# A change to a kernel

A Trainium2 kernel in Tile for eight cores. Each change is traced through the code before it is run; then its result is given, and at the end why.

## The inputs

From the reference program:

~~~python
kernel_name = 'mk_adaln_d2_jaxref_r8_3ee3b4'
~~~

The reference program's inputs, by name, type and shape, before any split over the cores:

~~~text
L0_attn_x: bfloat16 [1, 2048, 256]
L0_attn_Wq: bfloat16 [256, 256]
L0_attn_bq: bfloat16 [256]
L0_attn_Wk: bfloat16 [256, 256]
L0_attn_bk: bfloat16 [256]
L0_attn_Wv: bfloat16 [256, 256]
L0_attn_bv: bfloat16 [256]
L0_ffn_router_w: bfloat16 [8, 256]
L0_ffn_gate_w: bfloat16 [8, 256, 176]
L0_ffn_up_w: bfloat16 [8, 256, 176]
L0_ffn_down_w: bfloat16 [8, 176, 256]
L0_ffn_s_gate_w: bfloat16 [256, 352]
L0_ffn_s_gate_b: bfloat16 [352]
L0_ffn_s_up_w: bfloat16 [256, 352]
L0_ffn_s_up_b: bfloat16 [352]
L0_ffn_s_down_w: bfloat16 [352, 256]
L0_ffn_s_down_b: bfloat16 [256]
L0_c: bfloat16 [1, 256]
L0_wmod: bfloat16 [256, 1536]
L1_attn_A_l: bfloat16 [32, 32]
L1_attn_r_l: bfloat16 [1]
L1_attn_B_l: bfloat16 [32, 32]
L1_attn_C_l: bfloat16 [32, 32]
L1_ffn_weight: bfloat16 [256, 256]
L1_ffn_bias: bfloat16 [256]
L1_c: bfloat16 [1, 256]
L1_wmod: bfloat16 [256, 1536]
~~~

## The kernel

This version passes the check below. Parts that the changes do not touch are left out, as marked.

~~~python
import numpy as np
import concourse.bass as bass
import concourse.tile as tile
from concourse import mybir
F32 = mybir.dt.float32
BF = mybir.dt.bfloat16
ALU = mybir.AluOpType
ACT = mybir.ActivationFunctionType
AX = mybir.AxisListType
ET = mybir.EngineType
LIMIT = float((4 * 64) ** 2)
P = 128
CORES = [list(range(8))]
def input_shard_spec():
    return {"L0_attn_x": (None, ("core_a", "core_b", "hbm"), None)}
class K:
    def __init__(self, tc, ins, outs):
        self.tc, self.nc, self.ins, self.out = tc, tc.nc, ins, outs[0]
    def early_loads(self):
        nc, ins, w = self.nc, self.ins, self.w
        warm = w.tile([P, 1], F32, name="warm")
        nc.vector.memset(warm[:], 0.0)
        self.xt = w.tile([P, 2, 256], BF, name="xt")
        nc.sync.dma_start(out=self.xt[:], in_=ins["L0_attn_x"][0].rearrange("(s p) f -> p s f", p=P))
        self.wmod = [w.tile([P, 2, 1536], BF, name=f"wmod{l}") for l in range(2)]
        self.wm = [ins[f"L{l}_wmod"].rearrange("(k p) f -> p k f", p=P) for l in range(2)]
        self.c = [w.tile([P, 2], BF, name=f"c{l}") for l in range(2)]
# ... lines 28 to 30 left out
        def wload(name, key):
            t = w.tile([P, 2, 256], BF, name=name)
            nc.sync.dma_start(out=t[:], in_=ins[key].rearrange("(k p) f -> p k f", p=P))
            return t
        def col(key):
            t = w.tile([P, 2], BF, name=key + "_c")
            nc.sync.dma_start(out=t[:], in_=ins[key].rearrange("(k p) -> p k", p=P))
            return t
# ... lines 39 to 42 left out
        self.mhalf = w.tile([P, 2], F32, name="mhalf")
        nc.gpsimd.memset(self.mhalf[:], -0.5)
        self.ones = w.tile([P, P], BF, name="ones")
        nc.gpsimd.memset(self.ones[:], 1.0)
        self.idb = w.tile([P, P], BF, name="idb")
        nc.gpsimd.affine_select(out=self.idb[:], in_=self.ones[:], pattern=[[1, P]], compare_op=ALU.is_equal, fill=0.0, base=0, channel_multiplier=-1)
        junk = self.op.tile([P, 512], F32, tag="O", name="junk")
        for _ in range(34):
            nc.tensor.matmul(out=junk[:, 0:128], lhsT=self.ones[:], rhs=self.ones[:], start=True, stop=True)
        d = w.tile([P, 2, 4], BF, name="m4d")
        nc.gpsimd.affine_select(out=d[:], in_=self.ones[:, 0:8].rearrange("p (a i) -> p a i", a=2), pattern=[[-64, 2], [-16, 4]], compare_op=ALU.is_ge, fill=0.0, base=0, channel_multiplier=1)
        e = w.tile([P, 2, 4], BF, name="m4e")
        nc.gpsimd.affine_select(out=e[:], in_=d[:], pattern=[[64, 2], [16, 4]], compare_op=ALU.is_ge, fill=0.0, base=15, channel_multiplier=-1)
        m4 = w.tile([P, 4], BF, name="m4s")
        nc.gpsimd.tensor_tensor(out=m4[:], in0=e[:, 0, :], in1=e[:, 1, :], op=ALU.add)
        self.m4 = w.tile([P, 4, P], BF, name="m4")
        nc.vector.tensor_copy(out=self.m4[:], in_=m4[:].unsqueeze(2).to_broadcast([P, 4, P]))
        self.vk = w.tile([P, 2, 273], BF, name="vk")
        nc.gpsimd.memset(self.vk[:], 1.0)
        self.vmine = self.vk[:, :, 0:272].rearrange("p t (h d) -> p t h d", h=16)
        hd = w.tile([P, 8], BF, name="hd0")
        nc.gpsimd.affine_select(out=hd[:], in_=self.ones[:, 0:8], pattern=[[-16, 8]], compare_op=ALU.is_ge, fill=0.0, base=0, channel_multiplier=1)
        self.heads = w.tile([P, 8], BF, name="heads")
        nc.gpsimd.affine_select(out=self.heads[:], in_=hd[:], pattern=[[16, 8]], compare_op=ALU.is_ge, fill=0.0, base=15, channel_multiplier=-1)
        self.bkb, self.bqb = bk, bq
    def mid_loads(self):
        nc, ins, w = self.nc, self.ins, self.w
        nc.sync.dma_start(out=self.wmod[0][:, :, 512:1536], in_=self.wm[0][:, :, 512:1536])
        self.bv_r = self.row("L0_attn_bv")
        nc.sync.dma_start(out=self.c[1][:], in_=ins["L1_c"][0].rearrange("(k p) -> p k", p=P))
        self.rw = w.tile([8, 256], BF, name="rw")
        nc.sync.dma_start(out=self.rw[:], in_=ins["L0_ffn_router_w"][:, :])
    def row(self, key, n=256):
        t = self.w.tile([P, n], BF, name=key + "_r")
        self.nc.sync.dma_start(out=t[:], in_=self.ins[key].rearrange("(o f) -> o f", o=1).to_broadcast([P, n]))
        return t
    def late_loads(self):
        nc, ins, w = self.nc, self.ins, self.w
# ... lines 81 to 83 left out
        self.abc = w.tile([32, 3, 32], BF, name="abc")
# ... lines 85 to 87 left out
        self.fw = w.tile([P, 2, 256], BF, name="fw")
# ... lines 89 to 95 left out
        self.sel = w.tile([8, 11, P], BF, name="sel")
# ... lines 97 to 100 left out
        self.flag = w.tile([P, 1], F32, name="flag")
# ... lines 102 to 106 left out
        gw = ins["L0_ffn_gate_w"].rearrange("e (k p) i -> p k e i", p=P)
        uw = ins["L0_ffn_up_w"].rearrange("e (k p) i -> p k e i", p=P)
# ... lines 109 to 111 left out
    def dw_load(self):
        nc, ins = self.nc, self.ins
        nc.sync.dma_start(out=self.dw[:, 0:11, :], in_=ins["L0_ffn_down_w"].rearrange("e i f -> (e i) f").rearrange("(c p) f -> p c f", p=P))
        sd = ins["L0_ffn_s_down_w"]
        nc.sync.dma_start(out=self.dw[:, 11:13, :], in_=sd[0:256, :].rearrange("(c p) f -> p c f", p=P))
        nc.sync.dma_start(out=self.dw[0:96, 13, :], in_=sd[256:352, :])
    def pads(self):
        nc, w = self.nc, self.w
        self.gw = w.tile([P, 2, 1792], BF, name="gw")
        self.uw = w.tile([P, 2, 1792], BF, name="uw")
        self.dw = w.tile([P, 14, 256], BF, name="dw")
        self.sb = w.tile([P, 2, 384], BF, name="sbias")
# ... lines 124 to 127 left out
        self.idf = w.tile([P, P], F32, name="idf")
        nc.gpsimd.tensor_copy(out=self.idf[:], in_=self.idb[:])
        self.cb = [w.tile([P, 14, P], BF, name=f"cb{T}") for T in range(2)]
        for T in range(2):
            nc.gpsimd.memset(self.cb[T][:, 11:14, :], 0.5)
    def mod_prep(self, l):
        nc, w = self.nc, self.w
        c = self.c[l]
        th = w.tile([P, 2], F32, name=f"mt{l}")
        nc.scalar.activation(out=th[:], in_=c[:], func=ACT.Tanh, scale=0.5)
        nc.gpsimd.tensor_scalar(out=th[:], in0=th[:], scalar1=1.0, scalar2=0.5, op0=ALU.add, op1=ALU.mult)
        s = w.tile([P, 2], F32, name=f"ms{l}")
        nc.gpsimd.tensor_tensor(out=s[:], in0=th[:], in1=c[:], op=ALU.mult)
        hl = w.tile([P, 2, 2], BF, name=f"mhl{l}")
        nc.gpsimd.tensor_copy(out=hl[:, :, 0], in_=s[:])
        nc.gpsimd.tensor_tensor(out=hl[:, :, 1], in0=s[:], in1=hl[:, :, 0], op=ALU.subtract)
        return hl
    def mod_cols(self, l, hl, blocks, name):
        nc, w = self.nc, self.w
        n = len(blocks)
        ps = self.misc([P, n, 2, 2], F32)
# ... lines 149 to 153 left out
        o = w.tile([P, n, 2], F32, name=name)
# ... lines 155 to 157 left out
    def mod_bcast(self, l, hl):
        nc, w = self.nc, self.w
        hb = w.tile([P, 2, 2, P], BF, name=f"mhb{l}")
        nc.gpsimd.tensor_copy(out=hb[:], in_=hl[:].unsqueeze(3).to_broadcast([P, 2, 2, P]))
        return hb
    def mod_row(self, l, hb, b, nm, lo=True):
        nc, w = self.nc, self.w
        ps = self.misc([P, 256], F32)
        o = w.tile([P, 256], F32, name=nm)
        self.rows[nm] = o
# ... lines 168 to 177 left out
    def clamp_gate(self, t, name):
        nc, w = self.nc, self.w
        s = w.tile(list(t.shape), F32, name=name + "_s")
        nc.vector.tensor_scalar(out=s[:], in0=t, scalar1=0.0, scalar2=2.0, op0=ALU.is_ge, op1=ALU.mult)
        m = w.tile(list(t.shape), F32, name=name + "_m")
        nc.vector.scalar_tensor_tensor(out=m[:], in0=t, scalar=-1.0, in1=t, op0=ALU.mult, op1=ALU.max)
        nc.vector.tensor_scalar(out=m[:], in0=m[:], scalar1=0.25, scalar2=None, op0=ALU.max)
        o = w.tile(list(t.shape), F32, name=name)
        nc.vector.scalar_tensor_tensor(out=o[:], in0=s[:], scalar=-1.0, in1=m[:], op0=ALU.add, op1=ALU.mult)
        return o
    def stats(self, tiles, tag):
        nc, s = self.nc, self.s
        n = len(tiles)
        st = s.tile([P, n, 6], F32, tag=tag + "st", name=tag + "st")
        mv = s.tile([P, n, 2], F32, tag=tag + "mv", name=tag + "mv")
        for i in range(n):
            nc.vector.bn_stats(out=st[:, i, :], in_=tiles[i])
            nc.vector.bn_aggr(out=mv[:, i, :], in_=st[:, i, :])
        return mv, self.rstd(mv, n, tag)
    def rstd(self, mv, n, tag):
        nc, s = self.nc, self.s
        rs = s.tile([P, n], F32, tag=tag + "rs", name=tag + "rs")
        ve = s.tile([P, n], F32, tag=tag + "ve", name=tag + "ve")
        nc.vector.tensor_scalar(out=ve[:], in0=mv[:, :, 1], scalar1=1e-5, scalar2=None, op0=ALU.add)
        nc.gpsimd.tensor_tensor(out=rs[:], in0=ve[:], in1=self.mhalf[:, 0:n], op=ALU.pow)
        return rs
    def norm(self, out, in_, mv, rs, i):
        self.nc.vector.tensor_scalar(out=out, in0=in_, scalar1=mv[:, i, 0:1], scalar2=rs[:, i:i + 1], op0=ALU.subtract, op1=ALU.mult)
    def misc(self, shape, dt):
        return self.mp.tile(shape, dt, tag="m", name="misc")
    def big(self, shape, dt):
        return self.sp.tile(shape, dt, tag="S", name="big")
    def prep(self):
        nc, s, w = self.nc, self.s, self.w
        self.xn = w.tile([P, 2, 256], BF, name="xn")
# ... lines 213 to 215 left out
        self.bk = w.tile([P, 2], F32, name="bkf")
        nc.gpsimd.tensor_copy(out=self.bk[:], in_=self.bkb[:])
        self.bq = w.tile([P, 2], F32, name="bqf")
# ... lines 219 to 224 left out
        hT = w.tile([P, 2, 256], BF, name="hT")
        nc.vector.tensor_scalar(out=hT[:, 0, :], in0=pt[0][:], scalar1=m0c[:, 1, 0:1], scalar2=m0c[:, 0, 0:1], op0=ALU.mult, op1=ALU.add)
        nc.scalar.activation(out=hT[:, 1, :], in_=pt[1][:], func=ACT.Identity, scale=m0c[:, 1, 1:2], bias=m0c[:, 0, 1:2])
        self.kmine = w.tile([P, 2, 2, P], BF, name="kmine")
        qt = w.tile([P, 2, 256], BF, name="qt")
        self.Q = [[w.tile([P, 4, P], BF, name=f"Q{T}{c}") for c in range(2)] for T in range(2)]
        def proj(ps, wt, fo):
            for k in range(2):
                nc.tensor.matmul(out=ps, lhsT=wt[:, k, fo * P:(fo + 1) * P], rhs=hT[:, k, :], start=(k == 0), stop=(k == 1))
        def expand(eng, T, c):
            eng.tensor_tensor(out=self.Q[T][c][:], in0=qt[:, c, T * P:(T + 1) * P].unsqueeze(1).to_broadcast([P, 4, P]),
                              in1=self.m4[:], op=ALU.mult)
        pk = [self.misc([P, 256], F32) for _ in range(2)]
        pq = [self.op.tile([P, 512], F32, tag="O", name="pq") for _ in range(2)]
# ... lines 239 to 245 left out
        def values():
            for t in range(2):
                pv = self.misc([P, 256], F32)
                for k in range(2):
                    nc.tensor.matmul(out=pv[:], lhsT=hT[:, k, t * P:(t + 1) * P], rhs=self.wv[:, k, :], start=(k == 0), stop=(k == 1))
                nc.vector.tensor_copy(out=self.vmine[:, t, :, 0:16], in_=pv[:].rearrange("p (h d) -> p h d", d=16))
        def norms(t, out):
            sq = s.tile([P, 2, 256], BF, tag="sq", name="sq")
            nc.vector.tensor_tensor(out=sq[:] if t is qt else sq[:].rearrange("p c (j t) -> p j c t", j=2), in0=t[:], in1=t[:], op=ALU.mult)
            yield
            ps = self.misc([8, 2, 256], F32)
            for c in range(2):
                nc.tensor.matmul(out=ps[:, c, :], lhsT=self.heads[:], rhs=sq[:, c, :], start=True, stop=True)
            nc.vector.tensor_reduce(out=out, in_=ps[:], axis=AX.X, op=ALU.max)
        def rest():
# ... lines 261 to 271 left out
            self.qm = w.tile([8, 2], F32, name="qmax")
# ... lines 273 to 277 left out
        self.values, self.rest = values, rest
        return hl
    def exchange(self):
        nc, w, tc = self.nc, self.w, self.tc
        self.ek = w.tile([P, 8, 512], BF, name="ek")
        self.ev = w.tile([P, 8, 546], BF, name="ev")
        self.every = w.tile([32, 8, 256], BF, name="every")
        self.evo = [w.tile([P, 8, 256], BF, name=f"evo{T}") for T in range(2)]
        self.ccx = tc.collective(replica_groups=CORES, shared_outs=[self.ek[:], self.ev[:], self.every[:], self.evo[0][:], self.evo[1][:]], sems=5)
        cc = self.cc = self.ccx.__enter__()
        self.bcast(0, self.ek, self.kmine[:].rearrange("p j c t -> p (j c t)"))
        self.values()
    def own_slot(self):
        nc = self.nc
        nc.sync.dma_start(out=self.ek[:, bass.ds(self.pid, 1), :], in_=self.ek[:, 7:8, :])
        nc.sync.dma_start(out=self.ev[:, bass.ds(self.pid, 1), :], in_=self.ev[:, 7:8, :])
    def kv(self, slot, j):
        if slot < 0:
            return (lambda c: self.kmine[:, j, c, :]), (lambda h: self.vmine[:, j, h, :])
        kk = self.ek[:, slot, :].rearrange("p (j c t) -> p j c t", j=2, c=2)
        vv = self.ev[:, slot, :].rearrange("p (j d) -> p j d", j=2)[:, :, 0:272].rearrange("p j (h d) -> p j h d", h=16)
        return (lambda c: kk[:, j, c, :]), (lambda h: vv[:, j, h, :])
    def scores(self, st):
        nc, T, c = self.nc, st["T"], st["c"]
        kf, st["vf"] = self.kv(st["slot"], st["j"])
        S = st["S"] = self.sp.tile([P, 8, P], F32, tag="S", name="S")
        for n in (2, 4) if self.idle else (4,):
            for i in range(2):
                rows = slice(64 * i, 64 * i + 64)
                nc.tensor.matmul(out=S[:, 4 * i:4 * i + n, :], lhsT=kf(c)[rows], rhs=self.Q[T][c][rows, 0:n, :], start=True, stop=True, skip_group_check=True)
    def exp(self, st):
        pe = st["pe"] = self.s.tile([P, 8, P], BF, tag="pexp", name="pexp", bufs=4)
        self.nc.scalar.activation(out=pe[:], in_=st["S"][:], func=ACT.Exp, scale=0.25)
    def av(self, st):
        nc, T, c = self.nc, st["T"], st["c"]
        if st["first"]:
            self.O[T] = self.op.tile([P, 512], F32, tag="O", name="O")
        O = self.O[T][:, 0:272].rearrange("p (h d) -> p h d", h=16)
# ... lines 316 to 318 left out
        if st["last"]:
# ... lines 320 to 323 left out
            if c == 1 and st["done"] is not None:
                st["done"]()
    def pump(self):
        self.cols = 0
        for g in list(self.bg):
            if g[1] > 1:
                g[1] -= 1
                continue
            try:
                g[1] = next(g[0]) or 1
            except StopIteration:
                self.bg.remove(g)
        self.idle = self.cols < 200
    def attention(self, steps):
        n = len(steps)
        self.scores(steps[0])
        self.exp(steps[0])
        for i in range(n):
            if i == 20:
                self.bg.append([self.down_prep(), 1])
            if i == 3:
                next(self.late)
                self.late_loads()
            if i == 14:
                self.bg.append([self.bound(), 1])
            if i == self.late_at:
                self.bg.append([self.late, 1])
            nxt = steps[i + 1] if i + 1 < n else None
            if nxt:
                self.scores(nxt)
            if self.unsafe is not None and self.clean:
                self.guard([steps[i - 1]["pe"], steps[i]["pe"], nxt["S"]])
            if i > 0:
                self.av(steps[i - 1])
            self.pump()
            if nxt:
                self.exp(nxt)
        self.av(steps[-1])
    def bound(self):
        nc, s, w = self.nc, self.s, self.w
        km = s.tile([8, 2], F32, tag="km", name="km")
# ... lines 365 to 367 left out
        kx = s.tile([8, 1], F32, tag="kx", name="kx")
# ... lines 369 to 372 left out
        mx = s.tile([1, 1], F32, tag="kmx", name="kmx")
        nc.vector.tensor_reduce(out=mx[:], in_=px[:], axis=AX.X, op=ALU.max)
        flag = w.tile([1, 1], mybir.dt.int32, name="unsafe")
# ... lines 376 to 378 left out
    def guard(self, pending):
        nc, s, w, tc = self.nc, self.s, self.w, self.tc
        rv, self.unsafe = self.unsafe, None
        with tc.If(rv > 0):
            nc.vector.tensor_copy(out=self.ek[:, 7, :], in_=self.kmine[:].rearrange("p j c t -> p (j c t)"))
            nc.vector.tensor_copy(out=self.ev[:, 7, :], in_=self.vk[:].rearrange("p j d -> p (j d)"))
            mx = w.tile([P, 2, 2, 2, 4, P], BF, name="gmx")
            acc = s.tile([P, 2, 272], F32, tag="hid", name="gacc")
# ... lines 387 to 391 left out
            def fetch(n):
                kc = s.tile([P, 2, P], BF, tag="uc2", name="gkc")
                nc.gpsimd.tensor_copy(out=kc[:], in_=ek[:, bass.ds(n, 1), :].rearrange("p o (c t) -> p (o c) t", c=2))
                return kc
            def scores(kc, T, c, g):
                S = self.misc([P, 4, P], F32)
                rows = slice(64 * g, 64 * g + 64)
                nc.tensor.matmul(out=S[:], lhsT=kc[rows, c, :], rhs=self.Q[T][c][rows, :, :], start=True, stop=True)
                return S
            with tc.For_i(0, 16) as n:
                kc = fetch(n)
                for T, c, g in combos:
                    S = scores(kc, T, c, g)
                    nc.vector.tensor_tensor(out=mx[:, T, c, g], in0=S[:], in1=mx[:, T, c, g], op=ALU.max)
            for T, c, g in combos:
                row = s.tile([1, 4, P], BF, tag="sg4", name="grow")
# ... lines 408 to 411 left out
            with tc.For_i(0, 16) as n:
                kc = fetch(n)
                vc = s.tile([P, 16, 17], BF, tag="gvc", name="gvc", bufs=1)
                nc.gpsimd.tensor_copy(out=vc[:].rearrange("p h d -> p (h d)"), in_=ev[:, bass.ds(n, 1), 0:272].rearrange("p o d -> p (o d)"))
                for T, c, g in combos:
                    S = scores(kc, T, c, g)
                    pf = s.tile([P, 4, P], F32, tag="th4", name="gpf")
                    nc.vector.tensor_tensor(out=pf[:], in0=S[:], in1=mx[:, T, c, g], op=ALU.subtract)
                    pe = s.tile([P, 4, P], BF, tag="sg4", name="gpe")
# ... lines 421 to 427 left out
            for T in range(2):
                O = acc[:, T, :].rearrange("p (h d) -> p h d", h=16)
                rec = s.tile([P, 16], F32, tag="rec16", name="grec")
                nc.vector.reciprocal(out=rec[:], in_=O[:, :, 16])
                t = s.tile([P, 16, 16], F32, tag="att16", name="gatt")
# ... lines 433 to 445 left out
    def finish_half(self, T, c):
        nc, s, w = self.nc, self.s, self.w
        O = self.O[T][:, 0:272].rearrange("p (h d) -> p h d", h=16)
        if c != 1:
            self.x1[T] = w.tile([P, 256], F32, name=f"x1_{T}")
            self.st1[T] = w.tile([P, 1 if c is None else 2, 6], F32, name=f"st1_{T}")
        n = 16 if c is None else 8
        c = c or 0
        hs, fs = slice(8 * c, 8 * c + n), slice(P * c, P * c + 16 * n)
        rec = s.tile([P, n], F32, tag=f"rec{n}", name="rec")
        nc.vector.reciprocal(out=rec[:], in_=O[:, hs, 16])
        t = s.tile([P, n, 16], F32, tag=f"att{n}", name="att")
        nc.vector.tensor_tensor(out=t[:], in0=O[:, hs, 0:16], in1=rec[:].unsqueeze(2).to_broadcast([P, n, 16]), op=ALU.mult)
        x1 = self.x1[T]
        nc.vector.tensor_tensor(out=x1[:, fs], in0=t[:].rearrange("p h d -> p (h d)"), in1=self.ga0[:, fs], op=ALU.mult)
        nc.vector.tensor_tensor(out=x1[:, fs], in0=x1[:, fs], in1=self.base[T][:, fs], op=ALU.add)
        nc.vector.bn_stats(out=self.st1[T][:, c, :], in_=x1[:, fs])
    def ffn(self, T, tail):
        nc, s, w = self.nc, self.s, self.w
        x1 = self.x1[T]
        t = "tb"[tail]
        mv = s.tile([P, 1, 2], F32, tag="fmv", name="fmv")
        nc.vector.bn_aggr(out=mv[:, 0, :], in_=self.st1[T][:])
        rs = self.rstd(mv, 1, "f")
        xn = s.tile([P, 256], F32, tag="fxn", name="fxn")
        self.norm(xn[:], x1[:], mv, rs, 0)
        x1s = w.tile([P, 256], F32, name=f"x1s_{T}")
        nc.gpsimd.tensor_tensor(out=x1s[:], in0=x1[:], in1=self.R3[:], op=ALU.add)
        if tail:
            self.spin(10)
        else:
            yield 4
        pt = [self.misc([P, P], F32) for _ in range(2)]
        hf = s.tile([P, 2, P], F32, tag="hf", name="hf")
        hb = s.tile([P, 2, P], BF, tag="hb", name="hb")
# ... lines 481 to 483 left out
        for c in range(2):
            sc, bi = self.m0c2[:, 1, c:c + 1], self.m0c2[:, 0, c:c + 1]
            if tail and c == 1:
                nc.scalar.activation(out=hf[:, c, :], in_=pt[c][:], func=ACT.Identity, scale=sc, bias=bi)
            else:
                nc.vector.tensor_scalar(out=hf[:, c, :], in0=pt[c][:], scalar1=sc, scalar2=bi, op0=ALU.mult, op1=ALU.add)
            if tail:
                nc.vector.tensor_copy(out=hb[:, c, :], in_=hf[:, c, :])
        if tail:
            self.spin(3)
        else:
            nc.vector.tensor_copy(out=hb[:], in_=hf[:])
            yield 2
        hid = s.tile([P, 14, P], BF, tag="hid", name="hid")
        cn = s.tile([P, 8], F32, tag="cn", name="cn")
        cb = self.cb[T]
        def logits():
            pl = self.misc([P, 8], F32)
            self.cols += 256
            for c in range(2):
                nc.tensor.matmul(out=pl[:], lhsT=hf[:, c, :], rhs=self.rT[:, c, :], start=(c == 0), stop=(c == 1))
            return pl
        def route(pl):
            lg = s.tile([P, 8], F32, tag="lg", name="lg")
            nc.vector.tensor_copy(out=lg[:], in_=pl[:])
            mx = s.tile([P, 8], F32, tag="mx", name="mx")
            nc.vector.max(out=mx[:], in_=lg[:])
            dl = s.tile([P, 8], F32, tag="dl", name="dl")
            nc.vector.tensor_scalar(out=dl[:], in0=lg[:], scalar1=mx[:, 0:1], scalar2=None, op0=ALU.subtract)
            return lg, mx, dl
        def route2(lg, mx, dl):
            el = s.tile([P, 8], F32, tag="el", name="el")
            nc.scalar.activation(out=el[:], in_=dl[:], func=ACT.Exp)
            ce = s.tile([P, 8], F32, tag="ce", name="ce")
            den = s.tile([P, 1], F32, tag="den", name="den")
            nc.vector.scalar_tensor_tensor(out=ce[:], in0=lg[:], scalar=mx[:, 1:2], in1=el[:], op0=ALU.is_ge, op1=ALU.mult, accum_out=den[:])
            rd = s.tile([P, 1], F32, tag="rd", name="rd")
            nc.vector.reciprocal(out=rd[:], in_=den[:])
            nc.vector.tensor_scalar(out=cn[:], in0=ce[:], scalar1=rd[:], scalar2=None, op0=ALU.mult)
        def route_t():
            pc = self.op.tile([8, 512], F32, tag="O", name="pc")[:, 0:P]
            nc.tensor.transpose(out=pc, in_=cn[:], identity=self.idf[:])
            cT = s.tile([8, P], BF, tag="cT", name="cT")
            nc.vector.tensor_copy(out=cT[:], in_=pc)
            return cT
        def select(a, n, cT):
            pb = self.misc([P, n, P], F32) if tail else self.op.tile([P, 4, P], F32, tag="O", name="pb")[:, 0:n, :]
            for j in range(n):
                nc.tensor.matmul(out=pb[:, j, :], lhsT=self.sel[:, a + j, :], rhs=cT[:], start=True, stop=True)
            if tail:
                nc.scalar.copy(out=cb[:, a:a + n, :], in_=pb[:])
            else:
                nc.vector.tensor_copy(out=cb[:, a:a + n, :], in_=pb)
        def gate_up(ch, pg, pu, halves=(0, 1)):
            sh = ch >= 11
            self.cols += 256 * len(halves)
            for u in halves:
                wt, ps = ((self.gw, pg), (self.uw, pu))[u]
                for k in range(2):
                    nc.tensor.matmul(out=ps, lhsT=wt[:, k, ch * P:(ch + 1) * P], rhs=hb[:, k, :], start=(k == 0), stop=(k == 1 and not sh))
                if sh:
                    nc.tensor.matmul(out=ps, lhsT=self.sb[:, u, (ch - 11) * P:(ch - 10) * P], rhs=self.ones[:], start=False, stop=True)
        def act(a, n, pg, pu):
            m = 4 if tail else 2
            th = s.tile([P, n, P], F32, tag=f"th{m}", name="th")
            nc.scalar.activation(out=th[:], in_=pg, func=ACT.Tanh, scale=0.5)
            uc = s.tile([P, n, P], BF, tag=f"uc{m}", name="uc")
            if tail:
                nc.scalar.copy(out=uc[:], in_=pu)
            sg = s.tile([P, n, P], BF, tag=f"sg{m}", name="sg")
            nc.vector.scalar_tensor_tensor(out=sg[:], in0=th[:], scalar=1.0, in1=pg, op0=ALU.add, op1=ALU.mult)
            if tail and a == 11:
                nc.vector.scalar_tensor_tensor(out=hid[:, a:a + n, :], in0=sg[:], scalar=0.5, in1=uc[:], op0=ALU.mult, op1=ALU.mult)
            elif tail:
                nc.vector.tensor_tensor(out=hid[:, a:a + n, :], in0=sg[:], in1=uc[:], op=ALU.mult)
            else:
                nc.vector.tensor_tensor(out=uc[:], in0=sg[:], in1=pu, op=ALU.mult)
                nc.gpsimd.tensor_tensor(out=hid[:, a:a + n, :], in0=uc[:], in1=cb[:, a:a + n, :], op=ALU.mult)
        def scale(a, n):
            nc.vector.tensor_tensor(out=hid[:, a:a + n, :], in0=hid[:, a:a + n, :], in1=cb[:, a:a + n, :], op=ALU.mult)
        def down(pd, ch, i):
            self.cols += 256
            nc.tensor.matmul(out=pd, lhsT=hid[:, ch, :], rhs=self.dw[:, ch, :], start=(i == 0), stop=(i == 13))
        pd = self.op.tile([P, 512], F32, tag="O", name="pd")[:, 0:256] if tail else None
        if tail:
            done = 0
            def group(a, n):
                pg = self.big([P, 2, 4, P], F32)
                for j in range(n):
                    gate_up(a + j, pg[:, 0, j, :], pg[:, 1, j, :])
                return pg[:, 0, 0:n, :], pg[:, 1, 0:n, :]
            def down_group(a, n):
                nonlocal done
                for ch in range(a, a + n):
                    down(pd, ch, done)
                    done += 1
            pl = logits()
            g11 = group(11, 3)
            route2(*route(pl))
            act(11, 3, *g11)
            g0 = group(0, 4)
            self.tail = True
            yield 1
            cT = route_t()
            act(0, 4, *g0)
            g4 = group(4, 4)
            select(0, 4, cT)
            down_group(11, 3)
            scale(0, 4)
            yield 1
            select(4, 4, cT)
            act(4, 4, *g4)
            g8 = group(8, 3)
            scale(4, 4)
            down_group(0, 4)
            select(8, 3, cT)
            act(8, 3, *g8)
            down_group(4, 4)
            yield 1
            scale(8, 3)
            down_group(8, 3)
        else:
            tiles = {}
            def chunk(ch):
                a = ch - ch % 2
                if ch % 2 == 0:
                    tiles[a] = self.misc([P, 2, 2, P], F32)
                gate_up(ch, tiles[a][:, 0, ch % 2, :], tiles[a][:, 1, ch % 2, :])
            def pair(a):
                act(a, 2, tiles[a][:, 0], tiles[a][:, 1])
            chunk(12)
            yield 1
# ... lines 616 to 654 left out
            pd = self.op.tile([P, 512], F32, tag="O", name="pd")[:, 0:256]
            order = [12, 13] + list(range(12))
            for i, ch in enumerate(order):
# ... lines 658 to 660 left out
                if i % 3 == 1:
                    yield 1
            pc = self.misc([P, 2, 256], F32)
            self.cols += 1024
            for i in range(2):
                for c in range(2):
                    nc.tensor.matmul(out=pc[:, i, :], lhsT=self.m1b[:, i, c, :], rhs=self.bw[:, c, :], start=(c == 0), stop=(c == 1))
            self.C4 = w.tile([P, 256], F32, name="C4")
            nc.vector.tensor_tensor(out=self.R4[:], in0=pc[:, 0, :], in1=self.R4[:], op=ALU.add)
            nc.vector.tensor_copy(out=self.C4[:], in_=pc[:, 1, :])
            self.a_down = True
            while not self.tail:
                yield 1
        x2 = w.tile([P, 256], F32, name=f"x2_{T}")
        nc.vector.tensor_tensor(out=x2[:], in0=pd, in1=x1s[:], op=ALU.add)
        if T == 0:
            yield from self.mix_first(x2)
        else:
            yield from self.mix_rest(x2)
    def mix_first(self, x2):
        nc, s, w = self.nc, self.s, self.w
        mv, rs = self.stats([x2[:]], "f")
        xn = s.tile([P, 256], BF, tag="fxm", name="fxm")
        self.norm(xn[:], x2[:], mv, rs, 0)
        hm = s.tile([P, 256], F32, tag="hm", name="hm")
        nc.gpsimd.tensor_tensor(out=hm[:], in0=xn[:], in1=self.cap1[:], op=ALU.mult)
        h3 = w.tile([P, 256], BF, name="h3")
        nc.gpsimd.tensor_tensor(out=h3[:], in0=hm[:], in1=self.sa1[:], op=ALU.add)
        self.bcast(2, self.every, h3[0:32, :])
        b3 = w.tile([P, 256], F32, name="b3_0")
        xg = s.tile([P, 256], F32, tag="fxg", name="fxg")
        nc.gpsimd.tensor_tensor(out=b3[:], in0=x2[:], in1=self.G2[:], op=ALU.add)
        nc.gpsimd.tensor_tensor(out=xg[:], in0=xn[:], in1=self.G1[:], op=ALU.mult)
        nc.gpsimd.tensor_tensor(out=b3[:], in0=b3[:], in1=xg[:], op=ALU.add)
        yield 1
        mh = w.tile([P, 2, P], BF, name="mh")
        pm = self.misc([P, 2, P], F32)
        for c in range(2):
            nc.tensor.matmul(out=pm[:, c, :], lhsT=h3[:, c * P:(c + 1) * P], rhs=self.MT[:], start=True, stop=True)
        nc.vector.tensor_copy(out=mh[:], in_=pm[:])
        yield 1
        uw = s.tile([32, 2, 256], BF, tag="uw32", name="uw32")
        pu = self.misc([32, 2, 256], F32)
        for i in range(2):
            nc.tensor.matmul(out=pu[:, i, :], lhsT=self.abcT[:, 1 + i, :], rhs=self.every[:, 0, :], start=True, stop=True)
        nc.scalar.copy(out=uw[:, 0, :], in_=pu[:, 0, :])
        nc.vector.tensor_copy(out=uw[:, 1, :], in_=pu[:, 1, :])
        att = w.tile([P, 2, 256], BF, name="att1")
        attr = self.attr = w.tile([P, 2, 256], BF, name="attr")
        ps = [self.misc([P, 256], F32) for c in range(2)]
        for c in range(2):
            nc.tensor.matmul(out=ps[c][:], lhsT=uw[:, 0, c * P:(c + 1) * P], rhs=uw[:, 1, :], start=True, stop=True)
        for o, rows in ((attr, self.rga), (att, (self.ga1, self.ga1z))):
            for c in range(2):
                nc.vector.scalar_tensor_tensor(out=o[:, c, :], in0=ps[c][:], scalar=0.0, in1=rows[c][:], op0=ALU.max, op1=ALU.mult)
        pc = self.misc([P, 2, 256], F32)
        for i in range(2):
            for c in range(2):
                nc.tensor.matmul(out=pc[:, i, :], lhsT=self.m1b[:, 2 + i, c, :], rhs=attr[:, c, :], start=(c == 0), stop=(c == 1))
        nc.vector.tensor_tensor(out=self.G2r[:], in0=pc[:, 0, :], in1=self.G2[:], op=ALU.add)
        nc.vector.tensor_tensor(out=self.GC[:], in0=pc[:, 1, :], in1=self.G1[:], op=ALU.add)
        yield 1
        pa = self.misc([P, 256], F32)
        for c in range(2):
            nc.tensor.matmul(out=pa[:], lhsT=mh[:, c, :], rhs=att[:, c, :], start=(c == 0), stop=(c == 1))
        x3 = w.tile([P, 256], F32, name="x3_0")
        nc.vector.tensor_tensor(out=x3[:], in0=pa[:], in1=b3[:], op=ALU.add)
        yield from self.last(0, x3)
    def scaled_t(self, x, b, tag):
        nc = self.nc
        pt = [self.misc([P, P], F32) for _ in range(2)]
        o = self.s.tile([P, 2, P], BF, tag=tag, name=tag)
        for c in range(2):
            nc.tensor.transpose(out=pt[c][:], in_=x[:, c * P:(c + 1) * P], identity=self.idf[:])
        nc.scalar.mul(out=o[:, 1, :], in_=pt[1][:], mul=self.m1c[:, b, 1:2])
        nc.vector.tensor_scalar(out=o[:, 0, :], in0=pt[0][:], scalar1=self.m1c[:, b, 0:1], scalar2=None, op0=ALU.mult)
        return o
    def mix_rest(self, x2):
        nc, s, w = self.nc, self.s, self.w
        st = s.tile([P, 6], F32, tag="fst", name="fst")
        mv = s.tile([P, 1, 2], F32, tag="fmv", name="fmv")
        nc.vector.bn_stats(out=st[:], in_=x2[:])
        D = s.tile([P, 256], F32, tag="fxg", name="fxg")
        nc.gpsimd.tensor_tensor(out=D[:], in0=x2[:], in1=self.G1[:], op=ALU.mult)
        mh = self.scaled_t(x2, 5, "hb")
        nc.vector.bn_aggr(out=mv[:, 0, :], in_=st[:])
        rs = self.rstd(mv, 1, "f")
        b3 = w.tile([P, 256], F32, name="b3_1")
        nc.gpsimd.tensor_tensor(out=b3[:], in0=x2[:], in1=self.G2r[:], op=ALU.add)
        pa = self.misc([P, 256], F32)
        for c in range(2):
            nc.tensor.matmul(out=pa[:], lhsT=mh[:, c, :], rhs=self.attr[:, c, :], start=(c == 0), stop=(c == 1))
        nc.vector.scalar_tensor_tensor(out=D[:], in0=self.GC[:], scalar=mv[:, 0, 0:1], in1=D[:], op0=ALU.mult, op1=ALU.subtract)
        yield 1
        nc.vector.tensor_tensor(out=D[:], in0=pa[:], in1=D[:], op=ALU.subtract)
        x3 = w.tile([P, 256], F32, name="x3_1")
        nc.vector.scalar_tensor_tensor(out=x3[:], in0=D[:], scalar=rs[:, 0:1], in1=b3[:], op0=ALU.mult, op1=ALU.add)
        yield from self.last(1, x3)
    def last(self, T, x3):
        nc, s, w = self.nc, self.s, self.w
        st = s.tile([P, 6], F32, tag="fst", name="fst")
        mv = s.tile([P, 1, 2], F32, tag="fmv", name="fmv")
# ... lines 763 to 766 left out
        x3s = w.tile([P, 256], F32, name=f"x3s_{T}")
        nc.gpsimd.tensor_tensor(out=x3s[:], in0=x3[:], in1=self.R4[:], op=ALU.add)
        po = self.misc([P, 256], F32)
        for c in range(2):
            nc.tensor.matmul(out=po[:], lhsT=hb[:, c, :], rhs=self.bw[:, c, :], start=(c == 0), stop=(c == 1))
        E = s.tile([P, 256], F32, tag="fxg", name="E4")
        nc.vector.tensor_scalar(out=E[:], in0=self.C4[:], scalar1=mv[:, 0, 0:1], scalar2=None, op0=ALU.mult)
        yield 1
        nc.vector.tensor_tensor(out=E[:], in0=po[:], in1=E[:], op=ALU.subtract)
        fin = w.tile([P, 256], BF, name=f"fin{T}")
        nc.vector.scalar_tensor_tensor(out=fin[:], in0=E[:], scalar=rs[:, 0:1], in1=x3s[:], op0=ALU.mult, op1=ALU.add)
        self.gather(T, fin)
    def spin(self, n):
        junk = self.big([P, 512], F32)
        for _ in range(n):
            self.nc.tensor.matmul(out=junk[:], lhsT=self.ones[:], rhs=self.gw[:, 0, 0:512], start=True, stop=True)
    def bcast(self, i, every, src):
        sem = self.cc.sems[i]
        self.cc.remote_dma_broadcast_einops(every[:], src, remote_sem=sem, repeat="R p f -> S p R f")
        self.cc.wait_inc(sem, 16, acquire=[every[:]])
    def gather(self, T, fin):
        self.bcast(3 + T, self.evo[T], fin[:])
        o = self.out[0].rearrange("(r t p) f -> t p r f", t=2, p=P)
        self.nc.sync.dma_start(out=o[T], in_=self.evo[T][:])
    def late_prep(self, hl0):
        nc, w, s = self.nc, self.w, self.s
        self.rows = {}
        hb = self.mod_bcast(0, hl0)
        hl = self.mod_prep(1)
# ... lines 796 to 798 left out
        yield from self.mod_row(0, hb, 2, "ga0r")
        self.ga0 = self.clamp_gate(self.rows["ga0r"][:], "ga0")
        yield from self.mod_row(0, hb, 0, "sa0", False)
        yield from self.mod_row(0, hb, 1, "ca0", False)
        sa, ca = self.rows["sa0"], self.rows["ca0"]
        R1 = w.tile([P, 256], F32, name="R1")
        R2 = w.tile([P, 256], F32, name="R2")
# ... lines 806 to 808 left out
        self.base = [w.tile([P, 256], F32, name=f"base{T}") for T in range(2)]
# ... lines 810 to 821 left out
        self.rT = w.tile([P, 2, 8], F32, name="rT")
# ... lines 823 to 827 left out
        self.m1c = w.tile([P, 6, 2], F32, name="m1c")
# ... lines 829 to 831 left out
        self.m1b = w.tile([P, 4, 2, P], BF, name="m1b")
# ... lines 833 to 841 left out
        self.cap1 = w.tile([P, 256], F32, name="cap1")
# ... lines 843 to 845 left out
        self.ga1 = self.clamp_gate(self.rows["ga1r"][:], "ga1")
        yield 1
        self.G1 = w.tile([P, 256], F32, name="G1")
        self.G2 = w.tile([P, 256], F32, name="G2")
        nc.gpsimd.tensor_tensor(out=self.G1[:], in0=self.cap1[:], in1=self.ga1[:], op=ALU.mult)
        nc.gpsimd.tensor_tensor(out=self.G2[:], in0=self.sa1[:], in1=self.ga1[:], op=ALU.mult)
        self.ga1z = w.tile([P, 256], F32, name="ga1z")
# ... lines 853 to 856 left out
        self.R4 = w.tile([P, 256], F32, name="R4")
        nc.gpsimd.tensor_tensor(out=self.R4[:], in0=self.fb_r[:], in1=gb1[:], op=ALU.mult)
        ab = w.tile([P, 2], F32, name="absum")
        nc.vector.tensor_reduce(out=ab[:], in_=self.fw[:], axis=AX.X, op=ALU.add, apply_absolute_value=True)
        al = w.tile([P, 2], F32, name="alpha")
        nc.vector.scalar_tensor_tensor(out=al[:], in0=ab[:], scalar=1.0 / 256.0, in1=gbc[:], op0=ALU.mult, op1=ALU.mult)
        sg = w.tile([P, 2, 256], BF, name="sgnw")
# ... lines 864 to 866 left out
        self.rf = w.tile([P, 1], F32, name="rf")
        nc.gpsimd.tensor_copy(out=self.rf[:], in_=self.r_r[:])
        self.abcT = w.tile([32, 3, 32], BF, name="abcT")
# ... lines 870 to 875 left out
        self.bw = w.tile([P, 2, 256], BF, name="bwT")
        nc.vector.tensor_copy(out=self.bw[:].rearrange("p c (k o) -> p c k o", k=2), in_=pt[:])
        self.rga = [w.tile([P, 256], F32, name=f"rga{c}") for c in range(2)]
        nc.gpsimd.tensor_scalar(out=self.rga[0][:], in0=self.ga1[:], scalar1=self.rf[:, 0:1], scalar2=None, op0=ALU.mult)
        nc.gpsimd.tensor_scalar(out=self.rga[1][:], in0=self.ga1z[:], scalar1=self.rf[:, 0:1], scalar2=None, op0=ALU.mult)
        self.G2r = w.tile([P, 256], F32, name="G2r")
        self.GC = w.tile([P, 256], F32, name="GC")
        mt = w.tile([P, P], BF, name="MTA")
        nf = w.tile([P, 1], F32, name="nflag")
# ... lines 885 to 888 left out
    def down_prep(self):
        nc, w = self.nc, self.w
        self.R3 = w.tile([P, 256], F32, name="R3")
        nc.gpsimd.tensor_tensor(out=self.R3[:], in0=self.sdb_r[:], in1=self.gb0[:], op=ALU.mult)
        for ch in range(14):
            nc.vector.tensor_tensor(out=self.dw[:, ch, :], in0=self.dw[:, ch, :], in1=self.gb0[:], op=ALU.mult)
            yield 1
    def run(self):
        tc, nc = self.tc, self.nc
        with tc.sbuf_pool(name="w", bufs=1) as self.w, tc.sbuf_pool(name="s", bufs=2) as self.s, \
             tc.psum_pool(name="sp", bufs=2) as self.sp, tc.psum_pool(name="op", bufs=2) as self.op, \
             tc.psum_pool(name="mp", bufs=2) as self.mp, \
             tc.manual_schedule():
            w = self.w
            self.O = [None, None]
            self.early_loads()
            self.mid_loads()
            self.pid = nc.sync.partition_id()
            hl = self.prep()
            self.exchange()
            late = self.late_prep(hl)
            rest = self.rest()
            next(rest)
            self.bg = [[rest, 1]]
            self.x1, self.st1 = [None, None], [None, None]
            def start_a():
                self.bg.append([self.ffn(0, False), 1])
            steps = []
            own = [(-1, j) for j in range(2)]
            rem = [(s, j) for s in range(7) for j in range(2)]
            for T, ks, first, last, done in ((1, own, True, False, None), (0, own, True, False, None), (0, rem, False, True, start_a), (1, rem, False, True, None)):
                for i, (slot, j) in enumerate(ks):
                    for c in range(2):
                        steps.append(dict(T=T, slot=slot, j=j, c=c, first=(first and i == 0 and c == 0), last=(last and i == len(ks) - 1), done=done))
            self.late, self.late_at = late, 5
            self.a_down = False
            self.idle, self.cols, self.unsafe, self.clean = True, 0, None, False
            self.tail = False
            self.attention(steps)
            def drain(g):
                try:
                    next(g)
                    return True
                except StopIteration:
                    return False
            b = self.ffn(1, True)
            rest = [g[0] for g in self.bg]
            while not self.a_down:
                rest = [g for g in rest if drain(g)]
            self.bg = [[g, 1] for g in rest]
            while drain(b):
                self.pump()
            while self.bg:
                self.pump()
            self.ccx.__exit__(None, None, None)
def kernel(tc, ins, outs):
    K(tc, ins, outs).run()
~~~

## The check

Each version is built for the chip and then run in the instruction-level simulator with its race detector on. The run must end, and the outputs must be finite and agree with the reference within bounds. A version can fail by a data race, a semaphore race, a deadlock, NaN or inf, wrong values, a read of memory that it has not written, or a refusal by the build. The simulator fills memory that was never written with NaN and refuses most reads of bytes that still belong to an earlier tile. Tile gives a tile its slot at its first write; tiles of one tag take their slots in the order in which the code first writes them, while other ready work may be reordered; a deadlock over slots is found when the kernel is built.

## Change 1, to the kernel above

~~~diff
--- before.py
+++ after.py
@@ -443,6 +443,8 @@
             nc.vector.memset(pending[0][:], 1.0)
             nc.vector.memset(pending[1][:], 1.0)
             nc.vector.memset(pending[2][:], 0.0)
+    def a(self):
+        next(self.first, None)
     def finish_half(self, T, c):
         nc, s, w = self.nc, self.s, self.w
         O = self.O[T][:, 0:272].rearrange("p (h d) -> p h d", h=16)
@@ -467,13 +469,15 @@
         mv = s.tile([P, 1, 2], F32, tag="fmv", name="fmv")
         nc.vector.bn_aggr(out=mv[:, 0, :], in_=self.st1[T][:])
         rs = self.rstd(mv, 1, "f")
+        if tail:
+            self.a()
         xn = s.tile([P, 256], F32, tag="fxn", name="fxn")
         self.norm(xn[:], x1[:], mv, rs, 0)
         x1s = w.tile([P, 256], F32, name=f"x1s_{T}")
-        nc.gpsimd.tensor_tensor(out=x1s[:], in0=x1[:], in1=self.R3[:], op=ALU.add)
         if tail:
-            self.spin(10)
+            self.spin(6)
         else:
+            nc.gpsimd.tensor_tensor(out=x1s[:], in0=x1[:], in1=self.R3[:], op=ALU.add)
             yield 4
         pt = [self.misc([P, P], F32) for _ in range(2)]
         hf = s.tile([P, 2, P], F32, tag="hf", name="hf")
@@ -491,6 +495,8 @@
                 nc.vector.tensor_copy(out=hb[:, c, :], in_=hf[:, c, :])
         if tail:
             self.spin(3)
+            self.a()
+            nc.gpsimd.tensor_tensor(out=x1s[:], in0=x1[:], in1=self.R3[:], op=ALU.add)
         else:
             nc.vector.tensor_copy(out=hb[:], in_=hf[:])
             yield 2
@@ -521,7 +527,7 @@
             nc.vector.reciprocal(out=rd[:], in_=den[:])
             nc.vector.tensor_scalar(out=cn[:], in0=ce[:], scalar1=rd[:], scalar2=None, op0=ALU.mult)
         def route_t():
-            pc = self.op.tile([8, 512], F32, tag="O", name="pc")[:, 0:P]
+            pc = self.misc([8, P], F32)[:] if tail else self.op.tile([8, 512], F32, tag="O", name="pc")[:, 0:P]
             nc.tensor.transpose(out=pc, in_=cn[:], identity=self.idf[:])
             cT = s.tile([8, P], BF, tag="cT", name="cT")
             nc.vector.tensor_copy(out=cT[:], in_=pc)
@@ -543,7 +549,7 @@
                     nc.tensor.matmul(out=ps, lhsT=wt[:, k, ch * P:(ch + 1) * P], rhs=hb[:, k, :], start=(k == 0), stop=(k == 1 and not sh))
                 if sh:
                     nc.tensor.matmul(out=ps, lhsT=self.sb[:, u, (ch - 11) * P:(ch - 10) * P], rhs=self.ones[:], start=False, stop=True)
-        def act(a, n, pg, pu):
+        def act(a, n, pg, pu, between=None):
             m = 4 if tail else 2
             th = s.tile([P, n, P], F32, tag=f"th{m}", name="th")
             nc.scalar.activation(out=th[:], in_=pg, func=ACT.Tanh, scale=0.5)
@@ -552,6 +558,8 @@
                 nc.scalar.copy(out=uc[:], in_=pu)
             sg = s.tile([P, n, P], BF, tag=f"sg{m}", name="sg")
             nc.vector.scalar_tensor_tensor(out=sg[:], in0=th[:], scalar=1.0, in1=pg, op0=ALU.add, op1=ALU.mult)
+            if between:
+                between()
             if tail and a == 11:
                 nc.vector.scalar_tensor_tensor(out=hid[:, a:a + n, :], in0=sg[:], scalar=0.5, in1=uc[:], op0=ALU.mult, op1=ALU.mult)
             elif tail:
@@ -566,7 +574,7 @@
             nc.tensor.matmul(out=pd, lhsT=hid[:, ch, :], rhs=self.dw[:, ch, :], start=(i == 0), stop=(i == 13))
         pd = self.op.tile([P, 512], F32, tag="O", name="pd")[:, 0:256] if tail else None
         if tail:
-            done = 0
+            done, cts = 0, []
             def group(a, n):
                 pg = self.big([P, 2, 4, P], F32)
                 for j in range(n):
@@ -580,26 +588,24 @@
             pl = logits()
             g11 = group(11, 3)
             route2(*route(pl))
-            act(11, 3, *g11)
             g0 = group(0, 4)
-            self.tail = True
-            yield 1
-            cT = route_t()
+            act(11, 3, *g11, between=lambda: cts.append(route_t()))
+            (cT,) = cts
             act(0, 4, *g0)
             g4 = group(4, 4)
             select(0, 4, cT)
             down_group(11, 3)
+            self.a()
             scale(0, 4)
-            yield 1
-            select(4, 4, cT)
             act(4, 4, *g4)
             g8 = group(8, 3)
+            select(4, 4, cT)
             scale(4, 4)
             down_group(0, 4)
+            act(8, 3, *g8)
             select(8, 3, cT)
-            act(8, 3, *g8)
             down_group(4, 4)
-            yield 1
+            self.a()
             scale(8, 3)
             down_group(8, 3)
         else:
@@ -680,6 +686,7 @@
     def mix_first(self, x2):
         nc, s, w = self.nc, self.s, self.w
         mv, rs = self.stats([x2[:]], "f")
+        yield 1
         xn = s.tile([P, 256], BF, tag="fxm", name="fxm")
         self.norm(xn[:], x2[:], mv, rs, 0)
         hm = s.tile([P, 256], F32, tag="hm", name="hm")
@@ -687,17 +694,17 @@
         h3 = w.tile([P, 256], BF, name="h3")
         nc.gpsimd.tensor_tensor(out=h3[:], in0=hm[:], in1=self.sa1[:], op=ALU.add)
         self.bcast(2, self.every, h3[0:32, :])
+        yield 1
         b3 = w.tile([P, 256], F32, name="b3_0")
         xg = s.tile([P, 256], F32, tag="fxg", name="fxg")
         nc.gpsimd.tensor_tensor(out=b3[:], in0=x2[:], in1=self.G2[:], op=ALU.add)
         nc.gpsimd.tensor_tensor(out=xg[:], in0=xn[:], in1=self.G1[:], op=ALU.mult)
         nc.gpsimd.tensor_tensor(out=b3[:], in0=b3[:], in1=xg[:], op=ALU.add)
-        yield 1
         mh = w.tile([P, 2, P], BF, name="mh")
         pm = self.misc([P, 2, P], F32)
         for c in range(2):
             nc.tensor.matmul(out=pm[:, c, :], lhsT=h3[:, c * P:(c + 1) * P], rhs=self.MT[:], start=True, stop=True)
-        nc.vector.tensor_copy(out=mh[:], in_=pm[:])
+        nc.scalar.copy(out=mh[:], in_=pm[:])
         yield 1
         uw = s.tile([32, 2, 256], BF, tag="uw32", name="uw32")
         pu = self.misc([32, 2, 256], F32)
@@ -707,19 +714,20 @@
         nc.vector.tensor_copy(out=uw[:, 1, :], in_=pu[:, 1, :])
         att = w.tile([P, 2, 256], BF, name="att1")
         attr = self.attr = w.tile([P, 2, 256], BF, name="attr")
-        ps = [self.misc([P, 256], F32) for c in range(2)]
-        for c in range(2):
-            nc.tensor.matmul(out=ps[c][:], lhsT=uw[:, 0, c * P:(c + 1) * P], rhs=uw[:, 1, :], start=True, stop=True)
-        for o, rows in ((attr, self.rga), (att, (self.ga1, self.ga1z))):
-            for c in range(2):
-                nc.vector.scalar_tensor_tensor(out=o[:, c, :], in0=ps[c][:], scalar=0.0, in1=rows[c][:], op0=ALU.max, op1=ALU.mult)
+        ps = self.big([P, 2, 512], F32)[:, :, 0:256]
+        for c in range(2):
+            nc.tensor.matmul(out=ps[:, c, :], lhsT=uw[:, 0, c * P:(c + 1) * P], rhs=uw[:, 1, :], start=True, stop=True)
+        for c in range(2):
+            nc.vector.scalar_tensor_tensor(out=attr[:, c, :], in0=ps[:, c, :], scalar=0.0, in1=self.rga[c][:], op0=ALU.max, op1=ALU.mult)
+        yield 1
+        for c in range(2):
+            nc.vector.scalar_tensor_tensor(out=att[:, c, :], in0=ps[:, c, :], scalar=0.0, in1=(self.ga1, self.ga1z)[c][:], op0=ALU.max, op1=ALU.mult)
         pc = self.misc([P, 2, 256], F32)
         for i in range(2):
             for c in range(2):
                 nc.tensor.matmul(out=pc[:, i, :], lhsT=self.m1b[:, 2 + i, c, :], rhs=attr[:, c, :], start=(c == 0), stop=(c == 1))
         nc.vector.tensor_tensor(out=self.G2r[:], in0=pc[:, 0, :], in1=self.G2[:], op=ALU.add)
         nc.vector.tensor_tensor(out=self.GC[:], in0=pc[:, 1, :], in1=self.G1[:], op=ALU.add)
-        yield 1
         pa = self.misc([P, 256], F32)
         for c in range(2):
             nc.tensor.matmul(out=pa[:], lhsT=mh[:, c, :], rhs=att[:, c, :], start=(c == 0), stop=(c == 1))
@@ -745,6 +753,7 @@
         mh = self.scaled_t(x2, 5, "hb")
         nc.vector.bn_aggr(out=mv[:, 0, :], in_=st[:])
         rs = self.rstd(mv, 1, "f")
+        self.a()
         b3 = w.tile([P, 256], F32, name="b3_1")
         nc.gpsimd.tensor_tensor(out=b3[:], in0=x2[:], in1=self.G2r[:], op=ALU.add)
         pa = self.misc([P, 256], F32)
@@ -777,9 +786,10 @@
         nc.vector.scalar_tensor_tensor(out=fin[:], in0=E[:], scalar=rs[:, 0:1], in1=x3s[:], op0=ALU.mult, op1=ALU.add)
         self.gather(T, fin)
     def spin(self, n):
-        junk = self.big([P, 512], F32)
+        if self.junk is None:
+            self.junk = self.op.tile([P, 512], F32, tag="O", name="junk2")
         for _ in range(n):
-            self.nc.tensor.matmul(out=junk[:], lhsT=self.ones[:], rhs=self.gw[:, 0, 0:512], start=True, stop=True)
+            self.nc.tensor.matmul(out=self.junk[:], lhsT=self.ones[:], rhs=self.gw[:, 0, 0:512], start=True, stop=True)
     def bcast(self, i, every, src):
         sem = self.cc.sems[i]
         self.cc.remote_dma_broadcast_einops(every[:], src, remote_sem=sem, repeat="R p f -> S p R f")
@@ -923,23 +933,16 @@
             self.late, self.late_at = late, 5
             self.a_down = False
             self.idle, self.cols, self.unsafe, self.clean = True, 0, None, False
-            self.tail = False
+            self.tail, self.junk = False, None
             self.attention(steps)
-            def drain(g):
-                try:
-                    next(g)
-                    return True
-                except StopIteration:
-                    return False
-            b = self.ffn(1, True)
-            rest = [g[0] for g in self.bg]
+            (self.first,) = [g[0] for g in self.bg]
             while not self.a_down:
-                rest = [g for g in rest if drain(g)]
-            self.bg = [[g, 1] for g in rest]
-            while drain(b):
-                self.pump()
-            while self.bg:
-                self.pump()
+                next(self.first)
+            self.tail = True
+            for _ in self.ffn(1, True):
+                pass
+            for _ in self.first:
+                pass
             self.ccx.__exit__(None, None, None)
 def kernel(tc, ins, outs):
     K(tc, ins, outs).run()
~~~

### Trace

1. Hunks, in order.
- Method `a()` added: `next(self.first, None)`.
- `ffn` head: `self.a()` after `rstd`; `spin(10)` becomes `spin(6)`; for the tail, the `x1s` add (GpSimd, SBUF) moves behind `spin(3)` and a second `self.a()`.
- `route_t`: in the tail, `pc` goes from PSUM tag "O" to tag "m", `[8, P]` F32.
- `act`: a `between` callback after `sg`.
- Tail body: `g0` before `act(11,...)`, route_t inside that act, `select` calls moved, yields replaced by two `self.a()`.
- `mix_first`: yields moved; `mh` copied by ScalarE; `ps` goes from two "m" tiles to one "S" tile `[P, 2, 512]`; attr and att split by a yield.
- `mix_rest`: `self.a()` before `b3`.
- `spin`: one kept tile, tag "O", `self.junk`.
- `run`: the drain and pump loops replaced by one unpack, `next` until `a_down`, then B, then the rest of A.

2. PSUM size. "S" is 4 KiB times 2, which is 4 banks. "O" is 2 KiB times 2, which is 2 banks. "m" is at most 2 KiB times 2, which is 2 banks. The new `ps` is 2*512*4 = 4096 B, equal to the old S tile, and `pc` takes 512 B. The total stays at 8 banks, and each `ps[:, c, :]` is 1 KiB inside its own bank.

3. Advances of A against B, by hand. After `a_down`, A sits in `while not self.tail: yield 1`. `self.tail = True` precedes B.
- a1 (B after rstd): A leaves the loop, writes x2 and its stats, and stops at the new yield.
- a2 (after `spin(3)`): norm, h3, `bcast(2, ...)`.
- a3 (before `scale(0, 4)`): b3, pm, mh.
- a4 (before `scale(8, 3)`): uw, ps, attr.
- a5 (in mix_rest): att, pc, G2r, GC, pa, x3, then `last(0)` up to its printed yield.
- After B: the rest of `last(0)` and `gather(0, ...)`.

Does B read anything of A too early? `self.attr` is set at a4. `self.G2r` and `self.GC` are written at a5, before B's `in1=self.G2r[:]` and `in0=self.GC[:]`. All three are in place. A generator calling `next` on a different generator does not re-enter itself; only B calls `a()`, under `if tail` or in mix_rest, which only T=1 enters.

4. `(self.first,) = [g[0] for g in self.bg]` demands exactly one background generator after attention. Steps number 4+4+28+28 = 64, so there are 64 pumps. down_prep joins at i=20 with 14 yields and ends near 35. ffn(0) joins at the last T=0 step, av of step 35 at i=36, and cannot end before `tail`. bound joins at 14 and late at 5. The yields of late_prep, rest and bound are partly left out. Late's `base` must exist by finish_half(0) near i=36, and about 28 pumps remain. No printed line shows a leftover; this stays a residual risk.

5. Tag "O". At a1, A's `pd` is read by `in0=pd` for x2, so that slot is released. O[1] is read in finish_half before B starts. Then junk2 is first written by `spin(6)`, and B's pd by `down_group(11, 3)`. Can junk2 and pd B be starved? Two tiles face two slots, and both older holders are read by earlier instructions that need neither new tile. route_t no longer asks for an O slot in the tail, so no third claimant exists. Junk2 holds a different bank from pd, so its `start=True` cannot clear pd's bits: the Trainium skill limits the clear to one bank and the written quadrants.

6. Tag "S", first writes: g11, g0, g4, g8, ps.
- g4 needs g11, whose readers are tanh, the uc copy and sg in `act(11...)`, all issued earlier.
- g8 needs g0, read by `act(0, 4)`, and ps needs g4, read by `act(4, 4)` before a4.
- ps is read at a4 and a5, with no younger S tile.

With g0 moved ahead of `act(11)`, two tiles are live, which matches bufs=2.

7. Tag "m", first writes in the tail: pt, pt, pl, pc(route_t), pb(0), pm, pb(4), pb(8), pu, pt, pt (mix_rest), pc, pa(A), the hidden part of last(0), po(A), pa(B), the hidden part of last(1), po(B). Up to pu, each tile is read before the next-but-one is written. The suspicious holder is po(A): its read `in0=po[:], in1=E[:]` is written after all of B. Does it block B's later tiles in a cycle?

That read needs only po(A)'s matmuls and E(A), both produced at a5, and no younger "m" tile. First writes within a tag keep their order while other ready work may move ahead, so the vector read of po(A) can run while a younger tile waits for a slot. pa(B) needs mh and attr, and its read needs D, again nothing younger. The wait graph has no cycle. Lines 763 to 766 are left out; `po` takes an `hb` made there.

8. SBUF tags with two buffers. "fmv" order: A ffn, B ffn, mix_first, mix_rest, last(0), last(1). mix_first's tile at a1 takes A ffn's finished slot while B's waits for its norm. mix_rest's needs B ffn's, used up by then; last(0)'s needs mix_first's, read by the norm at a2. last(1)'s needs mix_rest's, read by the GC instruction.

"frs": rs of last(0) lives to the end; rs of last(1) takes the one from mix_rest, read by x3_1. No cycle.

"fxg": xg, D(B), E(A), E(B). E(A) follows xg's read at a3; E(B) follows D's read into x3_1.

"hb" in the printed lines: A's, B's, then mh(B). A's tile was consumed by A's gate_up long before.

9. Tail data order.
- `cn` is written by route2 before the between callback transposes it. `pc` is fp32 with an fp32 `cn` and `idf`, output `[8, 128]`; `misc(...)[:]` gives an AP.
- `cts` receives one entry, so `(cT,) = cts` unpacks.
- `scale(0,4)` follows `select(0,4)` and `act(0,4)`; `scale(4,4)` follows `act(4,4)` and `select(4,4)`; `scale(8,3)` follows both of its own.
- down order is 11..13, 0..3, 4..7, 8..10, which is 14 matmuls: start at i=0, stop at i=13. Each down_group follows its scale; chunks 11 to 13 carry the 0.5 in act.

The arithmetic of `hid` is unchanged.

10. The moved `x1s` add is on GpSimd with SBUF operands; R3 comes from down_prep. Its only printed read is B's `in1=x1s[:]`, far later.

11. Engine legality. `nc.scalar.copy(out=mh[:], in_=pm[:])` reads PSUM and writes SBUF, which ScalarE may do. attr and att each take one PSUM input, `ps`, with the second input in SBUF. That respects the skill's limit of one PSUM tensor input on VectorE. The matmul groups in ps use single matmuls, start and stop, one bank each.

12. Collective order. Every core now issues bcast on sem 2, then sem 4 (B's gather), then sem 3. Each uses its own `self.cc.sems[i]` and one `wait_inc(sem, 16, ...)`, so swapping gathers 0 and 1 shares no count. `h3` takes its data only from A's x2 and rows, and nothing of B written before the send reads `every`; PE's wait on `every` at a4 is met.

13. Weighing. No fault is found. The riskiest new access is the kept O tile beside pd, closed by A's `in0=pd` read at a1 before `spin(6)`. The po(A) slot held across the end of B is next, closed by its read needing no younger tile. What remains is the one-element unpack with partly hidden yields. The forecast is a pass.

Verdict before the run: it passes the check (chance of passing: 83 in 100).

### Result

The version passed the check.

## Why change 1 passed

A near version deadlocked:

~~~text
concourse.bass_interp.DeadlockException: Deadlock detected!
Tile misc_2164 (needed by I-2167, InstMatmult from kernel.py::742) is waiting for a slot of tag 'm' of pool 'mp' (bufs=2); all of that tag's slots are held by misc_2147, misc_2148.
If the tiles on a line above must be live at the same time, raise bufs= for their tag or give some of them another tag.
Core 0, ins I-2168, InstMatmult from kernel.py::742 deadlocked waiting for instruction I-2167, InstMatmult from kernel.py::742 to start in instruction I-2168
Core 0, ins I-2169, InstActivation from kernel.py::743 deadlocked waiting for instruction I-2168, InstMatmult from kernel.py::742 to complete in instruction I-2169
[cut]
~~~

From that version to this one:

~~~diff
--- before.py
+++ after.py
@@ -715,12 +715,12 @@
         att = w.tile([P, 2, 256], BF, name="att1")
         attr = self.attr = w.tile([P, 2, 256], BF, name="attr")
-        ps = [self.misc([P, 256], F32) for c in range(2)]
-        for c in range(2):
-            nc.tensor.matmul(out=ps[c][:], lhsT=uw[:, 0, c * P:(c + 1) * P], rhs=uw[:, 1, :], start=True, stop=True)
-        for c in range(2):
-            nc.vector.scalar_tensor_tensor(out=attr[:, c, :], in0=ps[c][:], scalar=0.0, in1=self.rga[c][:], op0=ALU.max, op1=ALU.mult)
-        yield 1
-        for c in range(2):
-            nc.vector.scalar_tensor_tensor(out=att[:, c, :], in0=ps[c][:], scalar=0.0, in1=(self.ga1, self.ga1z)[c][:], op0=ALU.max, op1=ALU.mult)
+        ps = self.big([P, 2, 512], F32)[:, :, 0:256]
+        for c in range(2):
+            nc.tensor.matmul(out=ps[:, c, :], lhsT=uw[:, 0, c * P:(c + 1) * P], rhs=uw[:, 1, :], start=True, stop=True)
+        for c in range(2):
+            nc.vector.scalar_tensor_tensor(out=attr[:, c, :], in0=ps[:, c, :], scalar=0.0, in1=self.rga[c][:], op0=ALU.max, op1=ALU.mult)
+        yield 1
+        for c in range(2):
+            nc.vector.scalar_tensor_tensor(out=att[:, c, :], in0=ps[:, c, :], scalar=0.0, in1=(self.ga1, self.ga1z)[c][:], op0=ALU.max, op1=ALU.mult)
         pc = self.misc([P, 2, 256], F32)
         for i in range(2):
~~~

The easiest break was `ps` in `mix_first`. Its matmuls and the `attr` reads are written at A's fourth advance. The `att` reads come after `yield 1`, at the `self.a()` in `mix_rest`. Between them B runs `mh = self.scaled_t(x2, 5, "hb")`, which needs fresh 'm' tiles.

The near version held two `self.misc` tiles for `ps` over that gap. Its message says every slot of 'm' (bufs=2) is held by misc_2147 and misc_2148, while misc_2164 waits at a matmult followed by an activation. Counted from the hunk headers of change 1, lines 742 and 743 are `scaled_t`'s transpose and its `nc.scalar.mul`, so misc_2164 is a tile of its `pt`. The two holders, numbered in a row, are the `ps` pair, the only tiles that the repair moves to another tag. The message names no last reader. Likely the `att` reads stand on VectorE behind `scaled_t`'s `tensor_scalar`, which needs `pt`.

The line that keeps this right is `ps = self.big([P, 2, 512], F32)[:, :, 0:256]`. Its tag "S" has no later tile in the printed code, since B's last group, g8, is written before A's fourth advance, and `act(4, 4, *g4)` has read g4 before. Both 'm' slots stay free for `scaled_t`.

`po` of `last(0)` is still held over the end of B, but it is one tile, so one slot goes on serving B. The deciding rule, from the message, is that a first write waits while every slot of its tag is held.

On a chip. No chip run of this version is shown, and a pass in the simulator leaves that open.

The trace in hindsight. The forecast was right. Step 6 decided it: `ps` is "read at a4 and a5, with no younger S tile". Step 7 is false where it says the read of po(A) "can run while a younger tile waits for a slot" because other work may move ahead. In the near version the `att` reads needed no younger tile's data either, yet the build deadlocked, so data needs alone do not close it. The true reason is the count: po(A) holds one of two slots, against two for the near `ps`. Step 13 repeats that reason and ranks the junk tile riskiest, passing over `ps`. The pass settles step 4's doubt about the one-element unpack. Steps 4 and 7 rested on left-out lines.

To carry over. When a yield is put between two reads of PSUM tiles, count the slots of their tag held over it, and check that what the other generator writes meanwhile still finds one free, counting engine order as well as data needs.
